# A change to a kernel

A Trainium2 kernel in Tile for eight cores. Each change is traced through the code before it is run; then its result is given, and at the end why.

## The inputs

From the reference program:

~~~python
kernel_name = 'mk_macaron_d1_jaxref_r8_39ad1c'
~~~

The reference program's inputs, by name, type and shape, before any split over the cores:

~~~text
L0_attn_x: bfloat16 [2, 1024, 128]
L0_attn_Wq: bfloat16 [128, 128]
L0_attn_Wk: bfloat16 [128, 128]
L0_attn_Wv: bfloat16 [128, 128]
L0_attn_Wb: bfloat16 [128, 4]
L0_attn_qc_w: bfloat16 [128, 4]
L0_attn_kc_w: bfloat16 [128, 4]
L0_attn_vc_w: bfloat16 [128, 4]
L0_attn_fir_s: bfloat16 [4, 32, 3]
L0_attn_fir_l: bfloat16 [4, 32, 31]
L0_attn_gW1: bfloat16 [640, 64]
L0_attn_gb1: bfloat16 [64]
L0_attn_gW2: bfloat16 [64, 4]
L0_attn_gb2: bfloat16 [4]
L0_attn_temp: bfloat16 [4]
L0_attn_eps_floor: bfloat16 [4, 4]
L0_attn_onorm_w: bfloat16 [32]
L0_attn_Wo: bfloat16 [128, 128]
L0_ffn_gate_w: bfloat16 [128, 8]
L0_ffn_gate_b: bfloat16 [8]
L0_ffn_w1: bfloat16 [8, 128, 512]
L0_ffn_b1: bfloat16 [8, 512]
L0_ffn_w2: bfloat16 [8, 512, 128]
L0_ffn_b2: bfloat16 [8, 128]
~~~

## The kernel

This version passes the check below. Parts that the changes do not touch are left out, as marked.

~~~python
import contextlib
import ml_dtypes
import numpy as np
import concourse.bass as bass
from concourse.libnrt import CoreAddress, get_dma_mask_from_physical, logical_to_physical_core_id
from concourse import mybir
from concourse.kernels.custom_comms.mesh import tile_mesh_allgather_device
A = mybir.ActivationFunctionType
O = mybir.AluOpType
X = mybir.AxisListType.X
f32 = mybir.dt.float32
bf = mybir.dt.bfloat16
GROUPS = [list(range(8))]
HALO = 33
NT = 256 + HALO
ND = 1
NM = 8 - ND
PDT = f32
def input_shard_spec():
    return {}
def _consts():
    i = np.arange(128)
    ident = np.eye(128)
    jj = i[:, None] % 32
    cc = np.arange(32)[None, :]
    c64 = np.arange(64)[None, :]
    blk = (i[:, None] % 64) // 32 == c64 // 32
# ... lines 28 to 33 left out
    for k in range(384):
        br, kind = k // 96, (k % 96) // 32
        if kind == 0:
            mean[k, br] = 1.0 / 32
        else:
            ind[k, br, kind - 1, :] = 1.0
    ind = ind.reshape(3, 128, 32).transpose(1, 0, 2).reshape(128, 96)
# ... lines 41 to 47 left out
    for e in range(8):
        ee[e, e, :] = 1.0
    p0 = 1.0 * (jj == cc)
    cb = np.concatenate([ident, mmask, amask, p0, headm, ind, mean, sm], 1)
    ce = np.concatenate([ee[:8].reshape(8, 1024), np.tile(np.arange(8)[:, None] / 16.0, (1, 128))], 1)
    cr = np.concatenate([i[:64, None] == i[None, :] % 32, i[:64, None] == i[None, :] % 64], 1)
    cf = np.concatenate([ident, np.tile(np.arange(8)[None] / 16.0, (128, 1))], 1)
# ... lines 55 to 61 left out
def kernel(tc, ins, outs):
# ... lines 63 to 65 left out
    V, S, G, PE, SP = nc.vector, nc.scalar, nc.gpsimd, nc.tensor, nc.sync
# ... lines 67 to 73 left out
    with st:
# ... lines 75 to 77 left out
        def T(shape, dt, name):
            return sb.tile(shape, dt, name=name)
        def PS(name, dt=f32, tag="b", bufs=None):
            bufs = bufs or (3 if tag in "bh" else 2)
            return ps.tile([128, 512 if dt == f32 else 1024], dt, name=name, tag=tag, bufs=bufs)
        def after(i):
            return tc.issue_after(i.ins)
        NCB = cb_np.shape[1]
        NCF = cf_np.shape[1]
# ... lines 87 to 100 left out
        def ldw1(eng, e0, e1):
            eng.dma_start(out=w1[:, e0:e1, :], in_=W1[e0:e1].rearrange("e d h -> d e h"))
        def ldw2(eng, e0, e1):
            eng.dma_start(out=w2[:, e0:e1].rearrange("p e c d -> p e (c d)"), in_=W2[e0:e1].rearrange("e (p c) d -> p e (c d)", c=4))
        pid = SP.partition_id()
        vpid = V.partition_id()
        S.dma_start(out=cf[:], in_=cfd[:, :])
        S.dma_start(out=gwb[:], in_=ins["L0_ffn_gate_w"][:, :])
        S.dma_start(out=b1z[:8, :], in_=ins["L0_ffn_b1"][:, :])
        ldw1(S, 0, 2)
        S.dma_start(out=gbb[:], in_=ins["L0_ffn_gate_b"][:].unsqueeze(0))
        xin = T([128, 3, 128], bf, "xin")
        V.memset(xin[:, 2, :], 0.0)
        SP.dma_start(out=xin[:, 0:2, :], in_=x[bass.ds(pid * 256, 256), :].rearrange("(p n) d -> p n d", p=128))
        SP.dma_start(out=xin[:HALO, 2, :], in_=x[bass.ds(((pid + 7) % 8) * 256 + 223, HALO), :])
        cw = T([128, 3, 4], bf, "cw")
        wqkv = T([128, 3, 128], bf, "wqkv")
        for k, n in enumerate("qkv"):
            SP.dma_start(out=cw[:, k, :], in_=ins["L0_attn_" + n + "c_w"][:, :])
        ldw1(SP, 2, 4)
        for k, n in enumerate("qkv"):
            SP.dma_start(out=wqkv[:, k, :], in_=ins["L0_attn_W" + n][:, :])
        ee = T([128, 9, 128], bf, "ee")
        G.memset(ee[:], 0.0)
        SP.dma_start(out=ee[:8].rearrange("p a b -> p (a b)"), in_=ced[:, :])
        SP.dma_start(out=b2[:8, :], in_=ins["L0_ffn_b2"][:, :])
        ldw1(SP, 4, 8)
        ldw2(SP, 0, 4)
        ldw2(SP, 4, 8)
        cr = T([64, 256], bf, "cr")
        SP.dma_start(out=cb[:], in_=cbd[:, :])
        core = T([128, 8], f32, "core")
        SP.dma_start(out=core[:], in_=cored[bass.ds(pid, 1), :, :].rearrange("o p k -> p (o k)"))
        off = [0]
        def cut(n, rows=128):
            ap = cb[:rows, off[0] : off[0] + n]
            off[0] += n
            return ap
# ... lines 139 to 154 left out
        wb = T([128, 4], bf, "wb")
        SP.dma_start(out=fw[:, 0:3], in_=ins["L0_attn_fir_s"][:, :, :].rearrange("h d k -> (h d) k"))
        SP.dma_start(out=fw[:, 3:34], in_=ins["L0_attn_fir_l"][:, :, :].rearrange("h d k -> (h d) k"))
        gw1x = T([128, 64], bf, "gw1x")
        gw1s = T([128, 3, 64], bf, "gw1s")
        gw1b = T([32, 4, 64], bf, "gw1b")
        gW1 = ins["L0_attn_gW1"]
        SP.dma_start(out=gw1s[:], in_=gW1[128:512, :].rearrange("(n p) k -> p n k", p=128))
        SP.dma_start(out=gw1b[:], in_=gW1[512:640, :].rearrange("(r d) k -> d r k", d=32))
        SP.dma_start(out=gw2s[:], in_=ins["L0_attn_gW2"][:, :])
        SP.dma_start(out=cr[:], in_=crd[:, :])
        SP.dma_start(out=rowb[:, 0:64], in_=ins["L0_attn_gb1"][:].unsqueeze(0))
        SP.dma_start(out=rowb[:, 64:68], in_=ins["L0_attn_gb2"][:].unsqueeze(0))
        SP.dma_start(out=rowb[:, 68:72], in_=ins["L0_attn_temp"][:].unsqueeze(0))
        SP.dma_start(out=rowb[:, 72:88], in_=ins["L0_attn_eps_floor"][:, :].rearrange("h r -> (h r)").unsqueeze(0))
        SP.dma_start(out=rowb[:, 88:120], in_=ins["L0_attn_onorm_w"][:].unsqueeze(0))
        SP.dma_start(out=gw1x[:], in_=gW1[0:128, :])
        SP.dma_start(out=wb[:], in_=ins["L0_attn_Wb"][:, :])
        wo = T([128, 128], bf, "wo")
        SP.dma_start(out=wo[:], in_=ins["L0_attn_Wo"][:, :])
        eps5 = T([128, 1], f32, "eps5")
        V.memset(eps5[:], 1e-5)
# ... lines 177 to 190 left out
        def dum(n, N=512, tag="b"):
            pwm = PS("pwm", tag=tag)
            for _ in range(n):
                i = PE.matmul(pwm[:, 0:N], lhsT=hot[:, 0:128], rhs=hot[:, 0:N], start=True, stop=True)
            return i
# ... lines 196 to 233 left out
        def ffn(nm, xt, nt, acc, fin=None, mid=None):
            C_ = [0, 128, 256][:nt]
            N = 256 + (HALO if nt == 3 else 0)
            M = 128 * nt
            f1 = nt == 3
            B8 = [128, nt, 8]
            ptr = PS(nm + "ptr", bf if f1 else f32, tag="g")
            xf = T([128, M], f32, nm + "xf")
            pl = PS(nm + "pl", tag="g")
# ... lines 243 to 246 left out
            def tr(t):
                PE.transpose(ptr[:, C_[t] : C_[t] + 128], xt[:, t, :], identb[:] if f1 else identf)
            def gate(t):
                PE.matmul(pl[:, 8 * t : 8 * t + 8], lhsT=xf[:, C_[t] : C_[t] + 128], rhs=gw[:], start=True, stop=True)
            def norm(t):
                V.tensor_scalar(xq[:, t, :], xt[:, t, :], mv[:, t, 0:1], rs[:, t : t + 1], op0=O.subtract, op1=O.mult)
                P = min(128, N - C_[t])
                PE.transpose(ptq[:, C_[t] : C_[t] + P], xq[:P, t, :], identb[:P, :P])
            def logit(t):
                V.scalar_tensor_tensor(lg[:, t, :], pl[:, 8 * t : 8 * t + 8], rs[:, t : t + 1], gb[:], op0=O.mult, op1=O.add)
# ... lines 257 to 259 left out
            if f1:
# ... lines 261 to 298 left out
                dum(3)
            else:
                mv, rs = layernorm(nm, [(xt[:, t, :], 128) for t in range(nt)], nt)
                with after(lnp[-1]):
# ... lines 303 to 327 left out
            for c in range(4):
                if c == 3:
                    if f1:
                        dum(2, tag="h")
                        folds1(0)
                        folds1(1)
                    else:
                        dum(3, 256, tag="h")
                    for t in range(nt):
# ... lines 337 to 350 left out
            def mask(e):
                V.scalar_tensor_tensor(xm[:, e, :], pmk[:, :N], (ND + e) / 16.0, xb[:], op0=O.is_equal, op1=O.mult)
            for e in range(2):
                mask(e)
            for c in range(4):
                p1m.append(PS(nm + "p1m", tag="b" if c < 3 else "h"))
                PE.matmul(p1m[c][:, :N], lhsT=b1c[:, c, :], rhs=selT[:, :N], start=True, stop=False)
            den = T(B8, f32, nm + "den")
# ... lines 359 to 399 left out
            def accum(p2s, ts, e0, e1):
                for e in range(e0, e1):
                    for p2, t in zip(p2s, ts):
                        ap = p2[:, 128 * (e - e0) : 128 * (e - e0) + 128]
                        if t == 1 and e in ((1, 2, 3) if f1 else (1, 2, 3, 4)):
                            yh = sb.tile([128, 128], f32, name=nm + "yh", tag="yh", bufs=4)
# ... lines 406 to 408 left out
                            side.append(yh)
                        else:
                            dst = fin if fin is not None and e == 7 else acc
                            V.scalar_tensor_tensor(dst[:, t, :], ap, wg[:, t, e : e + 1], acc[:, t, :], op0=O.mult, op1=O.add)
            pb2 = PS(nm + "pb2", tag="g")
            p2 = PS(nm + "p2", tag="h")
# ... lines 415 to 421 left out
            for k, (a, b) in enumerate(((1, 3), (3, 5), (5, 7), (7, 8))):
                tags = (["h", "g"], ["b"] * 2, ["h"] * 2, ["b"] * 2)[k]
                q = [PS(nm + "p2", tag=tags[t]) for t in range(2)]
                tt = (1, 0) if k == 2 and not f1 else (0, 1)
                for c, t in [(c, t) for c in range(4) for t in range(2)] if k == 0 else [(c, t) for t in tt for c in range(4)]:
                    PE.matmul(q[t][:, 0 : 128 * (b - a)], lhsT=h[:, c, C_[t] : C_[t] + 128], rhs=w2[:, a:b, c, :], start=c == 0, stop=c == 3)
                if k == 2 and f1:
# ... lines 429 to 472 left out
        def folds0():
            for k in range(3):
                G.tensor_tensor(dg[:, 4 * k : 4 * k + 4], identb[:].unsqueeze(1).broadcast_to([128, 4, 128]), cw[:, k, :].unsqueeze(2).broadcast_to([128, 4, 128]), op=O.mult)
        cwx = T([128, 3, 512], bf, "cwx")
        def folds1(k):
            pk = PS("pfold", tag="h")
            PE.matmul(pk[:], lhsT=ones, rhs=dg[:, 4 * k : 4 * k + 4, :].rearrange("p a b -> p (a b)"), start=True, stop=True)
            S.activation(cwx[:, k, :], pk[:], A.Copy)
            G.tensor_tensor(wf[:, :, k, :], cwx[:, k, :].rearrange("p (a b) -> p a b", a=4), wqkv[:, k, :].unsqueeze(1).broadcast_to([128, 4, 128]), op=O.mult)
        def foldfd(a, b):
            G.tensor_tensor(fd[:, a:b], identb[:].unsqueeze(1).broadcast_to([128, b - a, 128]), fw[:, a:b].unsqueeze(2).broadcast_to([128, b - a, 128]), op=O.mult)
        wse = T([32, 64], bf, "wse")
        wde = T([4, 2, 64], bf, "wde")
        def folds2r():
            G.tensor_copy(rowd[:, 0, :].rearrange("p (a b) -> p a b", a=2), rowb[:, 0:64].unsqueeze(1).broadcast_to([1, 2, 64]))
            G.tensor_copy(rowd[:, 1, :].rearrange("p (a b) -> p a b", a=4), rowb[:, 88:120].unsqueeze(1).broadcast_to([1, 4, 32]))
            G.tensor_copy(gw1d[:], gw1x[:].unsqueeze(1).broadcast_to([128, 2, 64]))
# ... lines 490 to 508 left out
        def folds2a():
            pst, pso = pss_
            S.activation(wse[:], pst[:32, 256:320], A.Copy)
            S.activation(wde[:].rearrange("p a b -> p (a b)"), pst[:4, 320:448], A.Copy)
            S.activation(wbm[:], pst[:, 0:256].rearrange("p (a b) -> p a b", a=4), A.Copy)
            S.activation(sm4[:, 0:30], pso[:, 0:30], A.Copy)
        def folds2e():
            V.tensor_scalar(rt[:], sm4[:, 4:8], 0.2, 10.0, op0=O.max, op1=O.min)
            V.reciprocal(rt[:], rt[:])
            G.tensor_tensor(wbd[:, 3], wbm[:, 3:4, :].broadcast_to([128, 4, 64]), headm.unsqueeze(2).broadcast_to([128, 4, 64]), op=O.mult)
# ... lines 519 to 533 left out
        def mid0():
            folds0()
        def mid2():
            folds2r()
            foldfd(8, 17)
            foldfd(17, 26)
            foldfd(26, 34)
        def mid1():
            foldfd(0, 8)
        with tc.manual_schedule(engines={mybir.EngineType.PE, mybir.EngineType.Pool, mybir.EngineType.DVE}):
# ... lines 544 to 550 left out
            xnb = T([128, 3, 128], bf, "xnb")
            pa = PS("pa", bf)
            pah = PS("pah", bf)
            xT = T([128, NT], bf, "xT")
            for t in range(2):
                V.tensor_scalar(xnb[:, t, :], x1[:, t, :], mv[:, t, 0:1], rs[:, t : t + 1], op0=O.subtract, op1=O.mult)
                PE.transpose(pa[:, 128 * t : 128 * t + 128], xnb[:, t, :], ident)
            V.tensor_scalar(xnb[:HALO, 2, :], xh, mv[:HALO, 2, 0:1], rs[:HALO, 2:3], op0=O.subtract, op1=O.mult)
            PE.transpose(pah[:, 0:HALO], xnb[:HALO, 2, :], ident[:HALO, :HALO])
            dum(1)
            V.tensor_copy(xT[:, HALO:].rearrange("c (p n) -> c n p", n=2), pa[:, 0:256].rearrange("c (n p) -> c n p", n=2))
            V.tensor_scalar(xT[:, 0:HALO], pah[:, 0:HALO], core[:, 0:1], None, op0=O.mult)
            folds2e()
        def hold(ap):
            pwm = PS("pwm")
            n = ap.shape[-1]
            PE.matmul(pwm[:, 0:n], lhsT=identf, rhs=ap, start=True, stop=True)
        def zero(p, n):
            PE.matmul(p[:, 0:n], lhsT=warm[:, 0:128], rhs=warm[:, 0:n], start=True, stop=False, skip_group_check=True)
        def hb(ap):
            return ap.unsqueeze(2).broadcast_to([128, 4, 32])
        def hv(ap):
            return ap.rearrange("p (h d) -> p h d", h=4)
        def hv2(ap):
            return ap.rearrange("p t (h d) -> p t h d", h=4)
        def hb2(ap):
            return ap.unsqueeze(3).broadcast_to([128, 2, 4, 32])
        H4 = [slice(32 * h, 32 * h + 32) for h in range(4)]
        DG = [(r, (r + k) % 4) for k in range(4) for r in range(4)]
        with tc.manual_schedule(engines={mybir.EngineType.PE, mybir.EngineType.DVE, mybir.EngineType.Activation, mybir.EngineType.Pool}):
            NV = NT - 3
# ... lines 582 to 612 left out
            def fir(n):
                for j in range(taps[0], min(34, taps[0] + n)):
                    if j < 3:
                        PE.matmul(pf[:, 0:256], lhsT=fd[:, j, :], rhs=vT[:, 28 + j : 284 + j], start=j == 0, stop=j == 2)
                    else:
                        PE.matmul(pf[:, 256:512], lhsT=fd[:, j, :], rhs=vT[:, j - 3 : j + 253], start=j == 3, stop=j == 33)
                taps[0] = min(34, taps[0] + n)
# ... lines 620 to 646 left out
            for q, src in enumerate((kn, kb)):
# ... lines 648 to 650 left out
                if not q:
                    S.activation(kkT[:, q].rearrange("p b c -> p (b c)"), pk[:, 0:256], A.Copy)
                else:
                    V.tensor_copy(kkT[:, q].rearrange("p b c -> p (b c)"), pk[:, 0:256])
            fir(3)
            def xpand(E, dst, src):
                E.tensor_tensor(dst, src.unsqueeze(2).broadcast_to([128, 4, 4, 32]), headm.unsqueeze(1).unsqueeze(3).broadcast_to([128, 4, 4, 32]), op=O.mult)
            stt = T([128, 2, 4, 2, 4], f32, "stt")
            G.memset(stt[:], 1.0)
# ... lines 660 to 666 left out
            for h in range(4):
# ... lines 668 to 678 left out
                if h == 0:
                    zc = T([128, 2, 2, 64], bf, "zc")
                    S.activation(zc[:], pgv, A.Copy)
                    G.tensor_tensor(z0[:, :, :, h, :], zc[:], mm, op=O.mult)
                else:
                    V.tensor_tensor(z0[:, :, :, h, :], pgv, mm, op=O.mult)
            for t in range(2):
# ... lines 686 to 696 left out
            def gatmm(h):
                pgat[h] = PS("pgat", tag="b" if h else "h")
                for t in range(2):
                    PE.matmul(pgat[h][:, 128 * t : 128 * t + 128], lhsT=kkT[H4[h], 0, t, :], rhs=qT[H4[h], t, :], start=True, stop=True, tile_position=(32 * h, 0))
            def gat(h):
                pav = pgat[h][:, 0:256].rearrange("p (t d) -> p t d", t=2)
                V.tensor_tensor(amx[:, :, h, :], pav, amask.unsqueeze(1).broadcast_to([128, 2, 128]), op=O.mult)
# ... lines 704 to 708 left out
            for k in range(5):
                if k < 4:
                    for t in range(2):
# ... lines 712 to 714 left out
                        pmv = pm[:, 0:512].rearrange("p (a h d) -> p a h d", a=2, h=4)
                        for a in range(2 if k < 3 else 1):
                            for h in range(4):
                                for r in range(2):
# ... lines 719 to 721 left out
                        elif t == 0:
                            V.tensor_copy(zn[:], pmv)
                        else:
                            S.activation(zn[:], pmv, A.Copy)
                for t in range(2):
# ... lines 727 to 730 left out
                    if t == 0 and k == 4:
                        V.tensor_copy(yb[t][k + 1][:], pyv[t])
                    else:
                        S.activation(yb[t][k + 1][:], pyv[t], A.Copy)
                if k < 4:
# ... lines 736 to 748 left out
            for t in range(2):
# ... lines 750 to 752 left out
                if t == 0:
                    V.tensor_scalar(an[t][:].rearrange("p a b -> p (a b)"), pA[:, 0:128], -1.0, None, op0=O.mult)
                else:
                    al = S.activation(an[t][:].rearrange("p a b -> p (a b)"), pA[:, 0:128], A.Copy, scale=-1.0)
            pw_ = PS("pw_")
# ... lines 758 to 784 left out
            def red(t, k):
                src = (bsq, br)[k][:, t, 0:2, :].rearrange("p r (h d) -> p r h d", h=4)
                V.tensor_reduce(stt[:, t, 0:2, k, :], src, axis=X, op=(O.add, O.max)[k])
# ... lines 788 to 791 left out
                PE.matmul(pSv[:, t, 0:32], lhsT=ident, rhs=p0, start=False, stop=False, skip_group_check=True)
            for r in range(4):
                for t in range(2):
                    for h in range(4):
                        PE.matmul(pSv[H4[h], t, 32:64], lhsT=knx[:, t, h, r, :], rhs=uw[t][:, h, 0, :], start=False, stop=False, skip_group_check=True)
                for t in range(2):
                    for h in range(4):
                        if r == 0:
                            PE.matmul(pSv[H4[h], t, 0:32], lhsT=an[t][H4[h], r, :], rhs=p0[H4[h], :], start=False, stop=False, tile_position=(32 * h, 32 * h), skip_group_check=True)
                        else:
                            PE.matmul(pSv[H4[h], t, :], lhsT=an[t][H4[h], r, :], rhs=sk[r][H4[h], t, :], start=False, stop=r == 3, tile_position=(32 * h, 32 * h), skip_group_check=True)
                V.tensor_copy(sk[r + 1][:], pSv)
                n = 2 if r < 3 else 1
                G.tensor_tensor(sbd[r + 1][:, 0:n], sk[r + 1][:, 0:n, 32:64].unsqueeze(2).broadcast_to([128, n, 4, 32]), headm.unsqueeze(1).unsqueeze(3).broadcast_to([128, n, 4, 32]), op=O.mult)
                fill(r)
                if r == 0:
                    for t in range(2):
                        for k in range(2):
                            PE.transpose(pbr[:, 256 * t + 128 * k : 256 * t + 128 * k + 128], brT[:, k, 128 * t : 128 * t + 128], ident)
                    S.activation(br[:, :, 0:2, :], pbr[:, 0:512].rearrange("p (t k c) -> p t k c", t=2, k=2), A.Copy)
                    S.activation(bsq[:, :, 0:2, :], br[:, :, 0:2, :], A.Square)
                if r == 1:
                    V.tensor_tensor(qh[:].rearrange("p a b -> p (a b)"), qT[:].rearrange("p a b -> p (a b)"), pw_[:, 0:256], op=O.subtract)
                if r == 2:
                    red(0, 1)
            s4 = sk[4]
            p1T = T([128, 32], bf, "p1T")
            V.transpose(p1T[:], s4[:, 1, 0:32])
            pmsg = PS("pmsg")
            zero(pmsg, 64)
            PE.matmul(pmsg[:, 32:64], lhsT=ident, rhs=s4[:, 1, 32:64], start=False, stop=False, skip_group_check=True)
            for h in range(4):
                PE.matmul(pmsg[H4[h], 0:32], lhsT=s4[H4[h], 0, 0:32], rhs=p1T[H4[h], :], start=False, stop=True, tile_position=(32 * h, 32 * h), skip_group_check=True)
                PE.matmul(pmsg[H4[h], 32:64], lhsT=p1T[H4[h], :], rhs=s4[H4[h], 0, 32:64], start=False, stop=True, tile_position=(32 * h, 32 * h), skip_group_check=True)
            mine = T([128, 64], bf, "mine")
            V.tensor_copy(mine[:], pmsg[:, 0:64])
            red(1, 1)
            red(0, 0)
            red(1, 0)
            V.tensor_scalar(stt[:, :, :, 0, :], stt[:, :, :, 0, :], 1.0 / 32, 1e-8, op0=O.mult, op1=O.max)
            tile_mesh_allgather_device(tc, ev[:, 3:11, :], mine[:], "R P F -> S P R F", replica_groups=GROUPS)
            prt = PS("prt")
            prv = prt[:, 0:256].rearrange("p (t c) -> p t c", t=2)
            for t in (1, 0):
                PE.matmul(prv[:, t, 0:32], lhsT=ident, rhs=qh[:, t, 0:32], start=True, stop=True)
            for t in (1, 0):
                for r in range(1, 4):
                    for h in range(4):
                        PE.matmul(prv[H4[h], t, H4[r]], lhsT=sk[r][H4[h], t, 0:32], rhs=qh[H4[h], t, H4[r]], start=True, stop=True, tile_position=(32 * h, 32 * h))
            rT = T([128, 2, 128], bf, "rT")
            r1b = T([128, 128], bf, "r1b")
            S.activation(r1b[:], prv[:, 1, :], A.Copy)
            S.activation(rT[:, 0, :], prv[:, 0, :], A.Copy)
            for t in range(2):
                for r in range(1, 4):
                    PE.matmul(ptk[H4[r], t, :], lhsT=qh[:, t, H4[r]], rhs=sbd[r][:, t].rearrange("p a b -> p (a b)"), start=False, stop=False, skip_group_check=True)
            for t in range(2):
                for r in range(1, 4):
                    PE.matmul(pot_[:, t, H4[r]], lhsT=sbd[r][:, t].rearrange("p a b -> p (a b)"), rhs=qh[:, t, H4[r]], start=False, stop=False, skip_group_check=True)
            s4q = sbd[4][:, 0].rearrange("p a b -> p (a b)")
            PE.matmul(pot_[:, 1, :], lhsT=s4q, rhs=r1b[:], start=False, stop=False, skip_group_check=True)
            PE.matmul(ptk[:, 1, :], lhsT=r1b[:], rhs=s4q, start=False, stop=False, skip_group_check=True)
            pr1 = PS("pr1")
            for h in range(4):
                PE.matmul(pr1[H4[h], 0:128], lhsT=s4[H4[h], 0, 0:32], rhs=r1b[H4[h], :], start=True, stop=True, tile_position=(32 * h, 32 * h))
            S.activation(rT[:, 1, :], pr1[:, 0:128], A.Copy)
            S.activation(stt[:, :, :, 0, :], stt[:, :, :, 0, :], A.Sqrt)
            for r, hf in ((0, 0), (0, 1), (1, 0)):
                PE.matmul(pg_[hf], lhsT=wbd[:, r, 2 * hf : 2 * hf + 2, :].rearrange("p a b -> p (a b)"), rhs=brT[:, r, :], start=False, stop=False, skip_group_check=True)
            pss = PS("pss")
            for t in range(2):
                PE.transpose(pss[:32, 128 * t : 128 * t + 128], stt[:, t].rearrange("p a b c -> p (a b c)"), identf)
            PE.matmul(pg_[1], lhsT=wbd[:, 1, 2:4, :].rearrange("p a b -> p (a b)"), rhs=brT[:, 1, :], start=False, stop=False, skip_group_check=True)
            stT = T([32, 256], bf, "stT")
            S.activation(stT[:], pss[:32, 0:256], A.Copy)
            def wstm(hf):
                PE.matmul(pg_[hf], lhsT=wst[:, 2 * hf : 2 * hf + 2, :].rearrange("p a b -> p (a b)"), rhs=stT[:], start=False, stop=False, skip_group_check=True)
            em = T([128, 3, 64], bf, "em")
            V.tensor_tensor(em[:], ev[:, bass.ds(vpid, 3), :], core[:, 1:4].unsqueeze(2).broadcast_to([128, 3, 64]), op=O.mult)
            sj = em[:, 0, 32:64]
            for j in range(2):
                px = PS("px")
                PE.matmul(px[:, 0:32], lhsT=ident, rhs=em[:, j + 1, 32:64], start=True, stop=False, skip_group_check=True)
                for h in range(4):
                    PE.matmul(px[H4[h], 0:32], lhsT=em[H4[h], j + 1, 0:32], rhs=sj[H4[h]], start=False, stop=True, tile_position=(32 * h, 32 * h), skip_group_check=True)
                if j == 0:
                    sn = T([128, 32], bf, "sin0")
                    V.tensor_copy(sn[:], px[:, 0:32])
                    sj = sn[:]
                wstm(j)
            sbd_in = T([128, 4, 32], bf, "sbd_in")
            V.tensor_tensor(sbd_in[:], px[:, 0:32].unsqueeze(1).broadcast_to([128, 4, 32]), headm.unsqueeze(2).broadcast_to([128, 4, 32]), op=O.mult)
            sinb = sbd_in[:].rearrange("p a b -> p (a b)")
            PE.matmul(po[:, 0:256], lhsT=sinb, rhs=rT[:].rearrange("p a b -> p (a b)"), start=False, stop=True, skip_group_check=True)
            for t in range(2):
                PE.matmul(ptk[:, t, :], lhsT=rT[:, t, :], rhs=sinb, start=False, stop=True, skip_group_check=True)
            sqT = T([128, 256], bf, "sqT")
            i = S.activation(sqT[:], po[:, 0:256], A.Square)
            S.activation(brT[:, 2, :], po[:, 0:256], A.Copy)
            mxd = T([128, 2, 4], f32, "mxd")
            V.tensor_reduce(mxd[:], hv2(ptk), axis=X, op=O.max)
            psd = PS("psd")
            PE.matmul(psd[:4, 0:256], lhsT=headm, rhs=sqT[:], start=True, stop=True)
            sdr = T([4, 256], f32, "sdr")
            i = S.activation(sdr[:], psd[:4, 0:256], A.Sqrt, scale=1.0 / 32)
            S.preload_act_table(A.Gelu)
            pmx = PS("pmx")
            for t in range(2):
                PE.transpose(pmx[:4, 128 * t : 128 * t + 128], mxd[:, t, :], identf)
            V.tensor_scalar(sdm[:4, :], sdr[:], 1e-4, None, op0=O.max)
            V.tensor_copy(sdm[32:36, :], pmx[:4, 0:256])
            for hf in range(2):
                PE.matmul(pg_[hf], lhsT=wbd[:, 2, 2 * hf : 2 * hf + 2, :].rearrange("p a b -> p (a b)"), rhs=brT[:, 2, :], start=False, stop=False, skip_group_check=True)
            for hf in range(2):
                PE.matmul(pg_[hf], lhsT=wsd[:, 2 * hf : 2 * hf + 2, :].rearrange("p a b -> p (a b)"), rhs=sdm[:], start=False, stop=True, skip_group_check=True)
            hm = T([128, 2, 256], bf, "hm")
            for hf in range(2):
                S.activation(hm[:, hf, :], pg_[hf], A.Gelu, bias=gb1)
            S.activation(br[:, :, 2, :], ptk, A.Copy)
            plg = PS("plg")
            PE.matmul(plg[:, 0:32], lhsT=onesf[:], rhs=b2t[0:1].rearrange("p a b -> p (a b)").unsqueeze(1).broadcast_to([1, 2, 16]), start=True, stop=False, skip_group_check=True)
            for t in range(2):
                for hf in range(2):
                    PE.matmul(plg[:, 16 * t + 8 * hf : 16 * t + 8 * hf + 8], lhsT=hm[:, hf, 128 * t : 128 * t + 128], rhs=gw2bd[:, hf].rearrange("p a b -> p (a b)"), start=False, stop=True, skip_group_check=True)
            dum(6)
            l = T([128, 8, 4], f32, "l")
            lp = plg[:, 0:32].rearrange("p (h r) -> p h r", r=4)
            mx = T([128, 8], f32, "mx")
            def b4(ap):
                return ap.unsqueeze(2).broadcast_to([128, 8, 4])
            V.tensor_reduce(mx[:], lp, axis=X, op=O.max)
            V.tensor_tensor(l[:], lp, b4(mx[:]), op=O.subtract)
            th = T([128, 8, 4], f32, "th")
            i = S.activation(th[:], l[:], A.Tanh, scale=0.5)
            S.preload_act_table(A.Sqrt)
            den = T([128, 8, 4], f32, "den")
            V.tensor_scalar(den[:], th[:], -1.0, 1.0, op0=O.mult, op1=O.add)
            V.reciprocal(den[:], den[:])
            ex = T([128, 8, 4], f32, "ex")
            V.scalar_tensor_tensor(ex[:], th[:], 1.0, den[:], op0=O.add, op1=O.mult)
            sx = T([128, 8], f32, "sx")
            V.tensor_reduce(sx[:], ex[:], axis=X, op=O.add)
            hold(sx[:])
            dum(4)
            fs = T([128, 8, 4], f32, "fs")
            V.tensor_tensor(fs[:].rearrange("p (t h) r -> p t h r", t=2), flr[:].rearrange("p (a b) -> p a b", a=4).unsqueeze(1).broadcast_to([128, 2, 4, 4]), sx[:].rearrange("p (t h) -> p t h", t=2).unsqueeze(3).broadcast_to([128, 2, 4, 4]), op=O.mult)
            V.tensor_tensor(ex[:], ex[:], fs[:], op=O.max)
            ws = T([128, 8], f32, "ws")
            we = T([128, 8], f32, "we")
            om = T([128, 2, 4, 128], f32, "om")
            oo = T([128, 2, 128], f32, "oo")
            ot = T([128, 2, 2, 128], f32, "ot")
            o2 = T([128, 2, 128], f32, "o2")
            os_ = T([128, 2, 4], f32, "os")
            onn = T([128, 2, 128], bf, "onn")
            pot = PS("pot", bf)
            oT = T([128, 256], bf, "oT")
            pat = PS("pat")
            x2 = T([128, 2, 128], f32, "x2")
            def wmul(E, t, r0, r1):
                n = r1 - r0
                wv = ex[:, 4 * t : 4 * t + 4, r0:r1].rearrange("p h r -> p r h").unsqueeze(3).broadcast_to([128, n, 4, 32])
                E.tensor_tensor(om[:, t, r0:r1, :].rearrange("p r (h d) -> p r h d", h=4), br[:, t, r0:r1, :].rearrange("p r (h d) -> p r h d", h=4), wv, op=O.mult)
            wmul(G, 1, 0, 2)
            wmul(V, 0, 0, 4)
            wmul(V, 1, 2, 4)
            V.tensor_tensor(ot[:, 0], om[:, 0, 0:2, :], om[:, 0, 2:4, :], op=O.add)
            G.tensor_tensor(ot[:, 1, 0, :], om[:, 1, 0, :], om[:, 1, 1, :], op=O.add)
            V.tensor_tensor(ot[:, 1, 1, :], om[:, 1, 2, :], om[:, 1, 3, :], op=O.add)
            V.tensor_tensor(oo[:, 0, :], ot[:, 0, 0, :], ot[:, 0, 1, :], op=O.add)
            V.tensor_tensor(oo[:, 1, :], ot[:, 1, 0, :], ot[:, 1, 1, :], op=O.add)
            V.tensor_reduce(ws[:], ex[:], axis=X, op=O.add)
            V.scalar_tensor_tensor(we[:], ws[:], 1e-5, ws[:], op0=O.mult, op1=O.mult)
            hold(oo[:, 0, 0:8])
            dum(4)
            for t in range(2):
                S.activation(o2[:, t, :], oo[:, t, :], A.Square)
                V.tensor_reduce(os_[:, t, :], hv(o2[:, t, :]), axis=X, op=O.add)
            V.scalar_tensor_tensor(os_[:].rearrange("p a b -> p (a b)"), os_[:].rearrange("p a b -> p (a b)"), 1.0 / 32, we[:], op0=O.mult, op1=O.add)
            S.activation(os_[:], os_[:], A.Sqrt)
            hold(os_[:].rearrange("p a b -> p (a b)"))
            dum(2, 256)
            osr = T([128, 2, 4], f32, "osr")
            V.reciprocal(osr[:], os_[:])
            for t in range(2):
                V.tensor_tensor(hv(onn[:, t, :]), hv(oo[:, t, :]), hb(osr[:, t, :]), op=O.mult)
                PE.transpose(pot[:, 128 * t : 128 * t + 128], onn[:, t, :], ident)
            dum(2, 256)
            V.tensor_copy(oT[:], pot[:, 0:256])
            for n in range(2):
                PE.matmul(pat[:, 128 * n : 128 * n + 128], lhsT=oT[:].rearrange("c (p n) -> c n p", n=2)[:, n, :], rhs=wop[:], start=True, stop=True)
            dum(3, 256)
            for n in range(2):
                V.tensor_tensor(x2[:, n, :], pat[:, 128 * n : 128 * n + 128], x1[:, n, :], op=O.add)
        x3 = T([128, 2, 128], f32, "x3")
        fin = T([128, 2, 128], bf, "fin")
        with tc.manual_schedule(engines={mybir.EngineType.PE, mybir.EngineType.DVE}):
            ffn("f2", x2, 2, x3, fin)
        fing = T([128, 8, 256], bf, "fing")
        G.memset(fing[:], 0.0)
        fsrc = fin[:].rearrange("p a b -> p (a b)")
        with tc.collective(replica_groups=GROUPS, shared_outs=[fing[:]], sems=1) as cc:
            (recv,) = cc.sems
            for arm in tc.SwitchCoreId([mybir.EngineType.Pool], n=128):
                rank = arm.logical % 8
                base = arm.logical - rank
                dst = logical_to_physical_core_id(base)
                to = CoreAddress.from_physical(dst)
                cc.remote_dma(fing[:, rank, :], fsrc, remote_sem=recv, pid=to.pnc, routing_id=to.rid, dma_engine_mask=get_dma_mask_from_physical(arm.pa.phys, dst))
                if rank == 0:
                    inc = sum(get_dma_mask_from_physical(logical_to_physical_core_id(base + r), dst).bit_count() for r in range(8))
                    cc.wait_inc(recv, inc, acquire=[fing[:]])
        ov = out.rearrange("(r p n) d -> p r (n d)", r=8, p=128)
        for k in range(4):
            (SP if k % 2 else S).dma_start(out=ov[:, 2 * k : 2 * k + 2, :], in_=fing[:, 2 * k : 2 * k + 2, :])
~~~

## The check

Each version is built for the chip and then run in the instruction-level simulator with its race detector on. The run must end, and the outputs must be finite and agree with the reference within bounds. A version can fail by a data race, a semaphore race, a deadlock, NaN or inf, wrong values, a read of memory that it has not written, or a refusal by the build. The simulator fills memory that was never written with NaN and refuses most reads of bytes that still belong to an earlier tile. Tile gives a tile its slot at its first write; tiles of one tag take their slots in the order in which the code first writes them, while other ready work may be reordered; a deadlock over slots is found when the kernel is built. The race detector takes semaphore waits and drains, with what follows from them, as order. Queue order serves between TensorE's matmuls and transposes, except in the row-tile case below; on another engine it does not order a compute instruction's write after an earlier compute instruction's read, whatever the distance. It also counts as data races, when nothing orders them, two engines on one PSUM bank and 32-partition quadrant, reads included; two matmuls from different row tiles of one tiling mode into one bank and quadrant; and two Pool instructions in which different Q7 cores both read or both write the same 16 partitions, the cores being counted from each operand's start partition. A wait on an engine's compute instruction covers its earlier compute instructions. Most reads of SBUF or PSUM bytes last written under another tensor's name are refused, padding included.

## Change 1, to the kernel above

~~~diff
--- before.py
+++ after.py
@@ -989,7 +989,9 @@
             ffn("f2", x2, 2, x3, fin)
         fing = T([128, 8, 256], bf, "fing")
         G.memset(fing[:], 0.0)
+        ov = out.rearrange("(r p n) d -> p r (n d)", r=8, p=128)
         fsrc = fin[:].rearrange("p a b -> p (a b)")
+        SP.dma_start(out=ov[:, 0, :], in_=fsrc)
         with tc.collective(replica_groups=GROUPS, shared_outs=[fing[:]], sems=1) as cc:
             (recv,) = cc.sems
             for arm in tc.SwitchCoreId([mybir.EngineType.Pool], n=128):
@@ -997,10 +999,11 @@
                 base = arm.logical - rank
                 dst = logical_to_physical_core_id(base)
                 to = CoreAddress.from_physical(dst)
-                cc.remote_dma(fing[:, rank, :], fsrc, remote_sem=recv, pid=to.pnc, routing_id=to.rid, dma_engine_mask=get_dma_mask_from_physical(arm.pa.phys, dst))
-                if rank == 0:
-                    inc = sum(get_dma_mask_from_physical(logical_to_physical_core_id(base + r), dst).bit_count() for r in range(8))
+                if rank:
+                    cc.remote_dma(fing[:, rank, :], fsrc, remote_sem=recv, pid=to.pnc, routing_id=to.rid, dma_engine_mask=get_dma_mask_from_physical(arm.pa.phys, dst))
+                else:
+                    inc = sum(get_dma_mask_from_physical(logical_to_physical_core_id(base + r), dst).bit_count() for r in range(1, 8))
+                    cc.wait_entry_barrier(synchronizes=[fing[:]])
                     cc.wait_inc(recv, inc, acquire=[fing[:]])
-        ov = out.rearrange("(r p n) d -> p r (n d)", r=8, p=128)
-        for k in range(4):
-            (SP if k % 2 else S).dma_start(out=ov[:, 2 * k : 2 * k + 2, :], in_=fing[:, 2 * k : 2 * k + 2, :])
+        for E, a, b in ((SP, 1, 2), (S, 2, 4), (SP, 4, 6), (S, 6, 8)):
+            E.dma_start(out=ov[:, a:b, :], in_=fing[:, a:b, :])
~~~

### Trace

1. Hunks in order.
 - Hunk 1a: `ov = out.rearrange(...)` moves up, above `fsrc`; it is only a view of the DRAM tensor.
 - Hunk 1b: a new `SP.dma_start(out=ov[:, 0, :], in_=fsrc)` reads `fin` (SBUF) and writes block 0 of `out` (DRAM). Every core runs it.
 - Hunk 2a: `cc.remote_dma` now runs only where `rank` is non-zero, so rank 0 no longer sends to itself. It touches `fing[:, 0, :]` and `recv`.
 - Hunk 2b: `inc` sums over `range(1, 8)`, where it summed over `range(8)`.
 - Hunk 2c: `cc.wait_entry_barrier(synchronizes=[fing[:]])` is added to the rank 0 arm.
 - Hunk 2d: the four output DMAs change from slices 0:2, 2:4, 4:6, 6:8 to 1:2, 2:4, 4:6, 6:8, with SP, S, SP, S as issuers. No pool tag and no PSUM bank is touched.

2. Shapes of the new DMA. `out.rearrange("(r p n) d -> p r (n d)", r=8, p=128)` has n = 2, so `ov` is [128, 8, 256] and `ov[:, 0, :]` is [128, 256]. `fin` is `T([128, 2, 128], bf, "fin")`, and `rearrange("p a b -> p (a b)")` gives [128, 256]. The counts agree.

 Could the dtype be a cast, which the Trainium skill's DMA page allows only from GpSimd? `fing` is bf and was already stored to `ov` from SP and S. `fin` is also bf, so the source dtype on that queue stays the same and no new cast arises. SBUF and DRAM are both reachable by DMA.

3. Does block 0 get the right rows? The input load is `x[bass.ds(pid * 256, 256), :].rearrange("(p n) d -> p n d", p=128)`, so partition p holds tokens 2p and 2p+1 of the core's 256. On rank 0, `ov[p, 0, :]` is rows 2p and 2p+1 of the first 256. Before the change, rank 0's `fsrc` went to `fing[:, 0, :]` and from there to `ov[:, 0, :]`. The bytes and their layout are unchanged for rank 0.

4. Is `fin` complete when SP reads it? The printed writer is `dst = fin if fin is not None and e == 7 else acc`, with `V.scalar_tensor_tensor(dst[:, t, :], ...)`. The last group `(7, 8)` gives e = 7. The exception `t == 1 and e in (1, 2, 3, 4)` does not cover e = 7, so both t = 0 and t = 1 take the `fin` branch. Most of `accum`'s callers are left out, but the old `remote_dma` read the same whole `fsrc`.

 The new read is of a Tile tile after those writes in the trace, so Tile puts a semaphore wait from VectorE to the SP DMA. The remote DMA on other ranks also reads `fin`; two reads do not conflict, and nothing writes `fin` later.

5. What do the other ranks put in `out`? Rank 3, for example, now writes its own `fin` into its block 0, where zeros from `G.memset(fing[:], 0.0)` used to go. Does that break the result? In the passing kernel the seven other cores sent only to `dst`, the physical core of `base`, so their `fing` stayed zero and their own `out` was zero in all eight blocks. Those outputs could not equal the reference, so a comparison per core can only rest on rank 0. The new data is finite. A check that added the cores' outputs together would notice, but no printed line does that.

6. Is `out` written twice? Block 0 is written by the new SP DMA only. The loop tuples give blocks 1, then 2 and 3, then 4 and 5, then 6 and 7. The union with block 0 is 0 to 7, each once. Two DMA writes in flight are not ordered by their queue, but these write disjoint DRAM bytes, so no order is needed.

7. Block 0 of `fing`. On rank 0 nobody sends to it now: senders use `fing[:, rank, :]` with rank 1 to 7. The first output DMA starts at `a = 1`, so slot 0 is never read. It holds memset zeros in any case, so an unwritten read cannot come from there.

8. Semaphore `recv`, by hand. Rank r adds the bit count of `get_dma_mask_from_physical(arm.pa.phys, dst)`, one per participating engine, and `arm.pa.phys` is the physical id of that arm. The wait uses `get_dma_mask_from_physical(logical_to_physical_core_id(base + r), dst)` for the same core.
 - Old: the sum over r = 0 to 7 matched eight senders.
 - New: r = 0 sends nothing and is left out of the sum; r = 1 enters both sides, r = 4 enters both sides, r = 7 enters both sides.
 
 With m set bits per mask, the arrivals are 7m and the wait is for 7m; unequal masks still agree term by term. A short count would hang and an over-count would pass early; neither occurs. The wait needs the complete total, so no partial set of increments can meet it.

9. The entry barrier. Removing rank 0's `remote_dma` removes whatever wait for its peers went with that call, so could a ready signal stay unconsumed, or the collective lack its entry wait on that arm? The replacement `cc.wait_entry_barrier(synchronizes=[fing[:]])` stands in the `else` arm ahead of `wait_inc`. The arms for ranks 1 to 7 still call `remote_dma`. So each arm has exactly one call that takes the barrier, in the position it had before. The Trainium skill does not say what this call does inside; its name and argument fit the removed wait.

10. Could a peer's write into rank 0's `fing` race with `G.memset(fing[:], 0.0)`? The memset precedes the collective, which lists `shared_outs=[fing[:]]`, and senders write after rank 0's readiness. That readiness belongs to the entry of the collective and not to rank 0's old send, so dropping the send leaves it in place. On the reading side `cc.wait_inc(recv, inc, acquire=[fing[:]])` comes before the four output DMAs, which Tile orders after it.

11. Deadlock by the new SP DMA? For its data it waits only for VectorE's writes to `fin`, which depend on no collective that follows. SP then issues blocks 1 and 4:6 after the acquire. Pool's arms do not wait for that DMA, because both only read `fin`. No cycle forms, and `ov` and `fsrc` are both defined before their first use.

12. Weighing. The riskiest new access is the explicit `wait_entry_barrier` on rank 0 with the shortened count. The `range(1, 8)` sum closes the count, and the one barrier call per arm closes the entry. The direct store of `fsrc` is closed by the `e == 7` branch for both halves and by the disjoint block ranges. What risk remains is an unseen rule of the builder on that call, or outputs of other ranks being looked at. The forecast is that the version passes.

Verdict before the run: it passes the check (chance of passing: 85 in 100).

### Result

The version passed the check.

## Why change 1 passed

A near version deadlocked:

~~~text
concourse.bass_interp.DeadlockException: Deadlock detected!
 Core 0 deadlocked waiting for Sem102 (collective_1_88), sem=80 is_ge 96 in instruction I-3793
 Core 0 deadlocked waiting for Sem96 (barrier_Pool_Activation_PE_DVE_SP_gather), sem=2 is_ge 4 in instruction I-3402
~~~

From that version to this one:

~~~diff
--- before.py
+++ after.py
@@ -1003,5 +1003,5 @@
                     cc.remote_dma(fing[:, rank, :], fsrc, remote_sem=recv, pid=to.pnc, routing_id=to.rid, dma_engine_mask=get_dma_mask_from_physical(arm.pa.phys, dst))
                 else:
-                    inc = sum(get_dma_mask_from_physical(logical_to_physical_core_id(base + r), dst).bit_count() for r in range(8))
+                    inc = sum(get_dma_mask_from_physical(logical_to_physical_core_id(base + r), dst).bit_count() for r in range(1, 8))
                     cc.wait_entry_barrier(synchronizes=[fing[:]])
                     cc.wait_inc(recv, inc, acquire=[fing[:]])
~~~

The easiest place to break was the count on `recv`. The change stops rank 0 from sending to itself, so one sender's increments vanish. The line that keeps this right is `inc = sum(... for r in range(1, 8))`, which drops the same sender from the announced total.

The near version kept `range(8)`. Its run reports Core 0 `waiting for Sem102 (collective_1_88), sem=80 is_ge 96`. The two versions differ only in that range, so the 16 missing counts are the term for r = 0, which no core sends any more. The seven real senders supply 80 in all. The second message, the barrier gather at 2 of 4, is likely a consequence: engines held by the first wait do not arrive.

`cc.wait_inc` by itself holds no engine. It announces the count, and the later reads of `fing` named in `acquire=[fing[:]]`, here the output DMAs, wait for it. With the shorter sum that wait is met exactly when all seven remote writes have landed.

Block 0 no longer needs `fing`: `SP.dma_start(out=ov[:, 0, :], in_=fsrc)` stores it from `fin`, and the four remaining ranges cover blocks 1 to 7 once each.

On a chip. No chip run of this version is shown, and a pass in the simulator leaves that open.

The trace in hindsight. The forecast was right. Step 8 decided it: the sum and the senders agree term by term, and "a short count would hang" names the near version's failure, when senders supply less than announced. One side remark there is loosely put: "A short count would hang and an over-count would pass early" has the directions open to reading; for the announced total, a value too large hangs (96 against 80) and one too small passes early. "With m set bits per mask, the arrivals are 7m" does not fit this run: 80 is not a multiple of 7, and the r = 0 mask has 16 bits; the term-by-term clause carries the step. Steps 9 and 10 guessed at the barrier call's inside; the pass settles that doubt, and step 5's about the other ranks' outputs, for the simulator only.

To carry over. When a change removes one sender from a remote exchange, check that the announced count drops exactly that sender's term, mask by mask, and that the data it carried reaches the output by another written path.
